# A change to a kernel

A Trainium2 kernel in Tile for eight cores. Each change is traced through the code before it is run; then its result is given, and at the end why.

## The inputs

From the reference program:

~~~python
kernel_name = 'mk_adj_resnorm_d2_adj_r2_957858'
~~~

The reference program's inputs, by name, type and shape, before any split over the cores:

~~~text
x: bfloat16 [16, 512, 512]
adj: bfloat16 [16, 512, 512]
L0_gnn_router_w: bfloat16 [512, 4]
L0_gnn_router_b: bfloat16 [4]
L0_gnn_expert_w: bfloat16 [4, 512, 512]
L0_gnn_bn_gamma: bfloat16 [4, 512]
L0_gnn_bn_beta: bfloat16 [4, 512]
L1_gnn_Wq: bfloat16 [512, 512]
L1_gnn_Wk: bfloat16 [512, 512]
L1_gnn_Wv: bfloat16 [512, 512]
L1_gnn_Wo: bfloat16 [512, 512]
~~~

## The kernel

This version passes the check below. Lines that stand in the diff are not repeated here, as marked.

~~~python
import contextlib
from collections import deque
import numpy as np
import concourse.bass as bass
from concourse import mybir
from concourse.kernels.custom_comms.operand import get_peer_info
from concourse.libnrt import ArmIdentity
F32 = mybir.dt.float32
BF16 = mybir.dt.bfloat16
I32 = mybir.dt.int32
AF = mybir.ActivationFunctionType
ALU = mybir.AluOpType
# ... lines 13 to 18 stand in the diff
T = 4
NE = 4
NH = 16
HD = 32
BN_EPS = 1e-5
LN_EPS = 1e-5
GROUPS = [list(range(8))]
def input_shard_spec():
    return {
        "x": (("core_a", "core_b", "hbm"), None, None),
        "adj": (("core_a", "core_b", "hbm"), None, None),
    }
def kernel(tc, ins, outs):
    nc = tc.nc
    x, adj, out = ins["x"], ins["adj"], outs[0]
    pid = nc.sync.partition_id()
    ident_np = np.eye(128, dtype=np.float32)
    sel_np = np.zeros((128, 16), np.float32)
    for p in range(16):
        sel_np[p, p % 8] = 1.0
    sel_np[0:8, 8] = 1.0
    sel_np[8:16, 9] = 1.0
    sel_np[:, 10:14] = np.arange(4)[None, :]
    ident_d = nc.inline_tensor(ident_np, "ident_f32")
    sel_d = nc.inline_tensor(sel_np, "sel_f32")
    pa_of = {}
    for k in range(128):
        a = ArmIdentity(k, n=128)
        pa_of[a.logical] = a.pa
    with contextlib.ExitStack() as st:
        cp = st.enter_context(tc.sbuf_pool(name="const", bufs=1))
        wp = st.enter_context(tc.sbuf_pool(name="work", bufs=1))
        pp = st.enter_context(tc.sbuf_pool(name="probs", bufs=2))
        sp = st.enter_context(tc.sbuf_pool(name="small", bufs=2))
        ps = st.enter_context(tc.psum_pool(name="ps", bufs=5))
        po = st.enter_context(tc.psum_pool(name="po", bufs=2))
        pf = st.enter_context(tc.psum_pool(name="pf", bufs=1))
        def bank(dt=F32):
            return ps.tile([128, 512 if dt == F32 else 1024], dt, name="s", tag="s")
        def olbank():
# ... lines 59 to 64 stand in the diff
        identf = cp.tile([128, 128], F32, name="identf")
        self32 = cp.tile([128, 16], F32, name="self32")
        rwb = cp.tile([128, T, NE], BF16, name="rwb")
# ... lines 68 to 82 stand in the diff
        nc.vector.memset(ones32[:], 1.0)
        eps = cp.tile([128, 1], F32, name="eps")
        nc.vector.memset(eps[:], LN_EPS)
        identb = cp.tile([128, 128], BF16, name="identb")
        nc.vector.tensor_copy(identb[:], identf[:])
        rwf = cp.tile([128, T, NE], F32, name="rwf")
        nc.vector.tensor_copy(rwf[:], rwb[:])
        def rsqrt_eps(dst, src):
            nc.scalar.activation(dst, src, AF.Ln, bias=eps[:])
            nc.scalar.activation(dst, dst, AF.Exp, scale=-0.5)
        xT = [wp.tile([128, T, N], BF16, name=f"xT{b}", tag=f"X{b}") for b in range(NB)]
        aT = [wp.tile([128, T, N], BF16, name=f"aT{b}", tag=f"D{b}") for b in range(NB)]
        eT = [wp.tile([128, T, N], BF16, name=f"eT{b}") for b in range(NB)]
        oT = [wp.tile([128, T, N], F32, name=f"oT{b}", tag=f"Z{b}") for b in range(NB)]
        tT = [wp.tile([128, T, N], BF16, name=f"tT{b}", tag=f"F{b}") for b in range(NB)]
        wsel = [wp.tile([128, T, D], BF16, name=f"wsel{b}", tag=f"C{b}") for b in range(NB)]
        ST = cp.tile([128, NB, T, 2], F32, name="ST")
        xs = cp.tile([128, NB, T], F32, name="xs")
        sc = cp.tile([128, NB, NE], F32, name="sc")
# ... lines 102 to 120 stand in the diff
                nc.tensor.matmul(
                    spm[:, 0:NE], lhsT=xs[:, b, h : h + 1].to_broadcast([128, 128]), rhs=rwf[:, h, :],
                    start=h == 0, stop=h == T - 1,
                )
            nc.vector.scalar_tensor_tensor(sc[:, b, :], spm[:, 0:NE], 1.0 / N, rbb[:], op0=ALU.mult, op1=ALU.add)
            mx = sp.tile([128, 1], F32, name="mx")
            nc.vector.tensor_reduce(mx[:], sc[:, b, :], axis=AX.X, op=ALU.max)
            pen = sp.tile([128, NE], F32, name="pen")
            nc.vector.tensor_scalar(pen[:], sc[:, b, :], mx[:], 4.0, op0=ALU.is_lt, op1=ALU.mult)
            nc.vector.tensor_tensor(pen[:], pen[:], iota, op=ALU.add)
            mi = sp.tile([128, 1], F32, name="mi")
            nc.vector.tensor_reduce(mi[:], pen[:], axis=AX.X, op=ALU.min)
            nc.vector.tensor_scalar_min(mi[:], mi[:], 3.0)
            nc.vector.tensor_copy(idx[:, b : b + 1], mi[:])
            nc.vector.tensor_scalar(oh[:, b, :], iota, mi[:], None, op0=ALU.is_equal)
            ev = nc.sync.value_load(idx[0:1, b : b + 1], min_val=0, max_val=NE - 1)
            nc.sync.dma_start(
                out=wsel[b][:],
                in_=ins["L0_gnn_expert_w"][bass.ds(ev, 1), :, :].rearrange("e (t p) k -> p (e t) k", p=128),
            )
        def agg(b):
            for h in range(T):
                tps = bank()
                for m in range(T):
                    nc.tensor.matmul(
                        tps[:], lhsT=xn[b][:, m, h * 128 : (h + 1) * 128], rhs=aT[b][:, m, :],
# ... lines 147 to 153 stand in the diff
                    nc.tensor.matmul(
                        ops[:], lhsT=wsel[b][:, h, k * 128 : (k + 1) * 128], rhs=tT[b][:, h, :],
                        start=h == 0, stop=h == T - 1,
                    )
                nc.scalar.activation(oT[b][:, k, :], ops[:], AF.Copy)
# ... lines 159 to 174 stand in the diff
        oha = cp.tile([16, 8, NE], F32, name="oha")
        with tc.collective(replica_groups=GROUPS, shared_outs=[oha[:]], sems=1) as cc:
# ... lines 177 to 185 stand in the diff
        sps = fbank()
        nc.tensor.transpose(sps[0:16, 0:128], ST[:].rearrange("p b t s -> p (b t s)"), identf[:])
        stm = cp.tile([16, 128], F32, name="stm")
        nc.vector.tensor_copy(stm[:], sps[0:16, 0:128])
        sta = cp.tile([16, 8, 128], F32, name="sta")
        with tc.collective(replica_groups=GROUPS, shared_outs=[sta[:]], sems=1) as cc:
# ... lines 192 to 223 stand in the diff
        for a in range(2):
            for b in range(NB):
                gtmp = sp.tile([128, T, NE], F32, name="gtmp")
                nc.vector.tensor_tensor(
                    gtmp[:],
                    gbT[:, a].rearrange("p e t -> p t e"),
                    oh[:, b, :].unsqueeze(1).to_broadcast([128, T, NE]),
                    op=ALU.mult,
                )
# ... lines 233 to 274 stand in the diff
        oTn = [wp.tile([128, T, N], BF16, name=f"oTn{b}", tag=["RWq", "RWk"][b]) for b in range(NB)]
        zT = [wp.tile([128, T, N], BF16, name=f"zT{b}", tag=f"F{b}") for b in range(NB)]
        zs = [wp.tile([128, T, N], BF16, name=f"zs{b}", tag=f"C{b}") for b in range(NB)]
        qT = [wp.tile([128, T, N], BF16, name=f"qT{b}", tag=f"A{b}") for b in range(NB)]
        kT = [wp.tile([128, T, N], BF16, name=f"kT{b}", tag=f"B{b}") for b in range(NB)]
        V = [wp.tile([128, T, D], BF16, name=f"V{b}", tag=f"D{b}") for b in range(NB)]
# ... lines 281 to 318 stand in the diff
            for k in range(T):
                nc.vector.tensor_tensor(zs[b][:, k, :], zT[b][:, k, :], rbc[b][:], op=ALU.mult)
        def qk_mm(b, d, w, f):
            for h in range(T):
                nc.tensor.matmul(
                    f[:], lhsT=wT[w][:, h, d * 128 : (d + 1) * 128], rhs=zT[b][:, h, :], start=h == 0, stop=h == T - 1
                )
        def qk_post(b, d, w, f):
            dst = qT if w == "Wq" else kT
            nc.vector.tensor_tensor(dst[b][:, d, :], f[:], rbc[b][:], op=ALU.mult)
        def v_mm(b, t, f):
            for h in range(T):
                nc.tensor.matmul(
                    f[:], lhsT=zT[b][:, h, t * 128 : (t + 1) * 128], rhs=wT["Wv"][:, h, :], start=h == 0, stop=h == T - 1
                )
        def v_post(b, t, f):
            nc.vector.tensor_scalar(V[b][:, t, :], f[:], rstd[b][:, t : t + 1], None, op0=ALU.mult)
        def wo_mm(b, t, f, ds=range(T), first=True, last=True):
            for d in ds:
                nc.tensor.matmul(
                    f[:], lhsT=oTn[b][:, d, t * 128 : (t + 1) * 128], rhs=wT["Wo"][:, d, :],
                    start=first and d == ds[0], stop=False if not last else d == ds[-1],
                )
        def res_mm(b, t, f):
            for k in range(T):
                nc.tensor.matmul(
# ... lines 345 to 359 stand in the diff
            recv = cc.sems[2 * b + half]
            g = G[b][half]
            t0 = 2 * half
            for arm in tc.SwitchCoreId([POOL], n=128):
                r = arm.logical % 8
                base = arm.logical - r
                root = pa_of[base]
                if r == 0:
                    total = 0
                    for s in range(1, 8):
                        total += get_peer_info(pa_of[base + s], root).peer_dma_mask.bit_count()
                    cc.wait_entry_barrier(synchronizes=[g[:]])
                    cc.wait_inc(recv, total, acquire=[g[:]])
                else:
                    info = get_peer_info(arm.pa, root)
                    cc.remote_dma(
                        g[:, r - 1].rearrange("p t c -> p (t c)"),
                        ob[b][:, t0 : t0 + 2, :].rearrange("p t c -> p (t c)"),
                        remote_sem=recv, pid=info.peer_pid, routing_id=info.peer_routing_id,
                        dma_engine_mask=info.peer_dma_mask,
                    )
            nc.sync.dma_start(out=outv[b, :, 0, t0 : t0 + 2], in_=ob[b][:, t0 : t0 + 2, :], cond=pid == 0)
# ... lines 382 to 399 stand in the diff
        def v_units(b):
            for t in range(T):
                unit(lambda f, t=t: v_mm(b, t, f), lambda f, t=t: v_post(b, t, f))
        def wo_units(b, half, cc):
            for t in (2 * half, 2 * half + 1):
# ... lines 405 to 415 stand in the diff
            b, half, q, mp = groups[g]
            n0 = half * 256
            tiles = [bank() for _ in range(4)]
            for mi in range(2):
                m = 2 * mp + mi
                for j in range(4):
                    nc.tensor.matmul(
                        tiles[j][:, mi * 256 : mi * 256 + 256],
                        lhsT=kT[b][32 * j : 32 * j + 32, q, m * 128 : (m + 1) * 128],
# ... lines 425 to 432 stand in the diff
                )
                if j % 2:
                    nc.vector.tensor_tensor(
                        p2[:, j - 1 : j + 1], p[:, j - 1 : j + 1],
# ... lines 437 to 442 stand in the diff
            if mp == 0:
                ols[g] = olbank()
            ol = ols[g - mp]
            p2 = p2s.pop(g)
            for mi in range(2):
                m = 2 * mp + mi
                for j in range(4):
                    h = 4 * q + j
                    nc.tensor.matmul(
                        ol[32 * j : 32 * j + 32, 0:256], lhsT=V[b][:, m, h * 32 : h * 32 + 32], rhs=p2[:, j, mi, :],
                        start=m == 0, stop=False,
                    )
                for j in range(4):
                    nc.tensor.matmul(
# ... lines 457 to 463 stand in the diff
                nc.vector.tensor_tensor(
                    oTn[b][:, q, half * 256 : half * 256 + 256], ol[:, 0:256], lr[:], op=ALU.mult
                )
        with tc.collective(
# ... lines 468 to 536 stand in the diff
~~~

## The check

Each version is built for the chip and then run in the instruction-level simulator with its race detector on. The run must end, and the outputs must be finite and agree with the reference within bounds. A version can fail by a data race, a semaphore race, a deadlock, NaN or inf, wrong values, a read of memory that it has not written, or a refusal by the build. The simulator fills memory that was never written with NaN and refuses most reads of bytes that still belong to an earlier tile. Tile gives a tile its slot at its first write; tiles of one tag take their slots in the order in which the code first writes them, while other ready work may be reordered; a deadlock over slots is found when the kernel is built.

## Change 1, to the kernel above

~~~diff
--- before.py
+++ after.py
@@ -13,6 +13,9 @@
 AX = mybir.AxisListType
 PE = mybir.EngineType.PE
 POOL = mybir.EngineType.Pool
+ACT = mybir.EngineType.Activation
+DVE = mybir.EngineType.DVE
+SP = mybir.EngineType.SP
 NB = 2
 N = 512
 D = 512
@@ -59,6 +62,7 @@
             return po.tile([128, 512], F32, name="ol", tag="ol")
         def fbank():
             return pf.tile([128, 512], F32, name="f", tag="f")
+        st.enter_context(tc.manual_schedule(engines={PE, ACT, DVE, SP}))
         nc.scalar.preload_act_table_set("natural_log_exp_and_others")
         xn = [wp.tile([128, T, D], BF16, name=f"xn{b}", tag=f"A{b}") for b in range(NB)]
         an = [wp.tile([128, T, N], BF16, name=f"an{b}", tag=f"B{b}") for b in range(NB)]
@@ -68,15 +72,30 @@
         rbb = cp.tile([128, NE], BF16, name="rbb")
         gb = cp.tile([32, 128], BF16, name="gb")
         wraw = {}
-        nc.gpsimd.dma_start(out=identf[:], in_=ident_d[:, :])
+        nc.scalar.dma_start(out=identf[:], in_=ident_d[:, :])
         for b in range(NB):
-            nc.sync.dma_start(out=xn[b][:], in_=x[b].rearrange("(t p) d -> p t d", p=128))
-            nc.scalar.dma_start(out=an[b][:], in_=adj[b].rearrange("(t p) m -> p t m", p=128))
-        nc.gpsimd.dma_start(out=rwb[:], in_=ins["L0_gnn_router_w"][:, :].rearrange("(t p) e -> p t e", p=128))
-        nc.gpsimd.dma_start(out=rbb[:], in_=ins["L0_gnn_router_b"][:].partition_broadcast(128))
+            xv = x[b].rearrange("(t p) d -> p t d", p=128)
+            av_ = adj[b].rearrange("(t p) m -> p t m", p=128)
+            if b == 0:
+                for i in range(2):
+                    nc.sync.dma_start(out=xn[b][:, 2 * i : 2 * i + 2, :], in_=xv[:, 2 * i : 2 * i + 2, :])
+                for i in range(2):
+                    nc.sync.dma_start(out=an[b][:, 2 * i : 2 * i + 2, :], in_=av_[:, 2 * i : 2 * i + 2, :])
+            else:
+                nc.sync.dma_start(out=xn[b][:], in_=xv)
+                nc.sync.dma_start(out=an[b][:], in_=av_)
+        nc.scalar.dma_start(out=rwb[:], in_=ins["L0_gnn_router_w"][:, :].rearrange("(t p) e -> p t e", p=128))
+        nc.scalar.dma_start(out=rbb[:], in_=ins["L0_gnn_router_b"][:].partition_broadcast(128))
         nc.gpsimd.dma_start(out=self32[:], in_=sel_d[:, :])
         nc.gpsimd.dma_start(out=gb[0:16, :], in_=ins["L0_gnn_bn_gamma"][:, :].rearrange("e (t k) -> (e t) k", k=128))
         nc.gpsimd.dma_start(out=gb[16:32, :], in_=ins["L0_gnn_bn_beta"][:, :].rearrange("e (t k) -> (e t) k", k=128))
+        warm = cp.tile([128, 512], BF16, name="warm")
+        nc.vector.memset(warm[:], 0.0)
+        def warm_pe(n):
+            w = olbank()
+            for _ in range(n):
+                nc.tensor.matmul(w[:], lhsT=warm[:, 0:128], rhs=warm[:], start=True, stop=True)
+        warm_pe(9)
         ones_f = cp.tile([128, 128], F32, name="ones_f")
         nc.vector.memset(ones_f[:], 1.0)
         ones32 = cp.tile([128, 32], BF16, name="ones32")
@@ -102,19 +121,22 @@
         oh = cp.tile([128, NB, NE], F32, name="oh")
         idx = cp.tile([128, NB], I32, name="idx")
         iota = self32[:, 10:14]
+        def transpose4(src, outs_, t_outer):
+            order = [(t, h) for t in range(T) for h in range(T)] if t_outer else [(t, h) for h in range(T) for t in range(T)]
+            for t, h in order:
+                nc.tensor.transpose(
+                    outs_[h][:, t * 128 : (t + 1) * 128], src[:, t, h * 128 : (h + 1) * 128], identb[:]
+                )
         def x_transpose(b):
+            tps = [bank(BF16) for _ in range(T)]
+            transpose4(xn[b], tps, b == 0)
             for h in range(T):
-                tp = bank(BF16)
-                for t in range(T):
-                    nc.tensor.transpose(tp[:, t * 128 : (t + 1) * 128], xn[b][:, t, h * 128 : (h + 1) * 128], identb[:])
-                nc.scalar.activation(xT[b][:, h, :], tp[:, 0:512], AF.Copy, accum_out=xs[:, b, h : h + 1])
+                nc.scalar.activation(xT[b][:, h, :], tps[h][:, 0:512], AF.Copy, accum_out=xs[:, b, h : h + 1])
         def adj_transpose(b):
+            tps = [bank(BF16) for _ in range(T)]
+            transpose4(an[b], tps, b == 0)
             for m in range(T):
-                tp = bank(BF16)
-                for t in range(T):
-                    nc.tensor.transpose(tp[:, t * 128 : (t + 1) * 128], an[b][:, t, m * 128 : (m + 1) * 128], identb[:])
-                nc.vector.tensor_copy(aT[b][:, m, :], tp[:, 0:512])
-                nc.scalar.activation(eT[b][:, m, :], tp[:, 0:512], AF.Exp, scale=2.0)
+                nc.vector.tensor_copy(aT[b][:, m, :], tps[m][:, 0:512])
         def route(b):
             spm = fbank()
             for h in range(T):
@@ -147,7 +169,7 @@
                         start=m == 0, stop=m == T - 1,
                     )
                 nc.vector.tensor_copy(tT[b][:, h, :], tps[:])
-        def expert(b):
+        def expert(b, extra_act=None, extra_dve=None):
             for k in range(T):
                 ops = bank()
                 for h in range(T):
@@ -159,16 +181,30 @@
                 bs = sp.tile([128, 6], F32, name="bs")
                 nc.vector.bn_stats(bs[:], oT[b][:, k, :])
                 nc.vector.bn_aggr(ST[:, b, k, :], bs[:])
+                if extra_act:
+                    extra_act(k)
+                if extra_dve:
+                    extra_dve(k)
+        rsw = {w: cp.tile([128, T], F32, name=f"rs{w}") for w in ("Wq", "Wk", "Wv")}
+        def row_mean(w, t):
+            junk = sp.tile([128, D], BF16, name="junk")
+            nc.scalar.activation(junk[:], wraw[w][:, t, :], AF.Copy, scale=1.0 / D, accum_out=rsw[w][:, t : t + 1])
+        def center(w):
+            for t in range(T):
+                nc.vector.tensor_scalar(wraw[w][:, t, :], wraw[w][:, t, :], rsw[w][:, t : t + 1], None, op0=ALU.subtract)
+        def load_w(w):
+            wraw[w] = wp.tile([128, T, D], BF16, name=f"raw{w}", tag=f"R{w}")
+            nc.sync.dma_start(out=wraw[w][:], in_=ins[f"L1_gnn_{w}"][:, :].rearrange("(t p) h -> p t h", p=128))
         x_transpose(0)
         adj_transpose(0)
         route(0)
         agg(0)
+        load_w("Wq")
         x_transpose(1)
         adj_transpose(1)
         route(1)
-        for w in ("Wq", "Wk", "Wv", "Wo"):
-            wraw[w] = wp.tile([128, T, D], BF16, name=f"raw{w}", tag=f"R{w}")
-            nc.sync.dma_start(out=wraw[w][:], in_=ins[f"L1_gnn_{w}"][:, :].rearrange("(t p) h -> p t h", p=128))
+        for w in ("Wk", "Wv", "Wo"):
+            load_w(w)
         ohs = cp.tile([16, NE], F32, name="ohs")
         nc.vector.tensor_scalar(ohs[:], oh[0:16, 0, :], self32[0:16, 8:9], None, op0=ALU.mult)
         nc.vector.scalar_tensor_tensor(ohs[:], oh[0:16, 1, :], self32[0:16, 9:10], ohs[:], op0=ALU.mult, op1=ALU.add)
@@ -177,9 +213,26 @@
             (recv,) = cc.sems
             inc = cc.remote_dma_broadcast_einops(oha[:], ohs[:], remote_sem=recv, repeat="R p f -> S p R f")
             cc.wait_inc(recv, inc, acquire=[oha[:]])
-        expert(0)
+        expert(0, extra_act=lambda k: row_mean("Wq", k))
+        for t in range(T):
+            row_mean("Wk", t)
         agg(1)
-        expert(1)
+        center("Wq")
+        center("Wk")
+        match = cp.tile([16, 8, NB], F32, name="match")
+        mtmp = cp.tile([16, 8, NB, NE], F32, name="mtmp")
+        for b in range(NB):
+            nc.vector.tensor_tensor(
+                mtmp[:, :, b, :], oha[:], oh[0:16, b, :].unsqueeze(1).to_broadcast([16, 8, NE]), op=ALU.mult
+            )
+        nc.vector.tensor_reduce(match[:], mtmp[:], axis=AX.X, op=ALU.add)
+        cps = olbank()
+        nc.tensor.matmul(
+            cps[:, 0:16], lhsT=ones_f[0:16, :], rhs=match[:].rearrange("p r b -> p (r b)"), start=True, stop=True
+        )
+        gps = bank(BF16)
+        nc.tensor.transpose(gps[:, 0:32], gb[:], identb[0:32, 0:32])
+        expert(1, extra_act=lambda k: row_mean("Wv", k))
         sq = cp.tile([128, NB, T], F32, name="sq")
         nc.vector.tensor_tensor(sq[:], ST[:, :, :, 0], ST[:, :, :, 0], op=ALU.mult)
         nc.vector.tensor_tensor(ST[:, :, :, 1], ST[:, :, :, 1], sq[:], op=ALU.add)
@@ -192,32 +245,21 @@
             (recv,) = cc.sems
             inc = cc.remote_dma_broadcast_einops(sta[:], stm[:], remote_sem=recv, repeat="R p f -> S p R f")
             cc.wait_inc(recv, inc, acquire=[sta[:]])
-        match = cp.tile([16, 8, NB], F32, name="match")
-        mtmp = cp.tile([16, 8, NB, NE], F32, name="mtmp")
-        for b in range(NB):
-            nc.vector.tensor_tensor(
-                mtmp[:, :, b, :], oha[:], oh[0:16, b, :].unsqueeze(1).to_broadcast([16, 8, NE]), op=ALU.mult
-            )
-        nc.vector.tensor_reduce(match[:], mtmp[:], axis=AX.X, op=ALU.add)
-        selm = cp.tile([16, 8, NB, 8], F32, name="selm")
-        for b in range(NB):
-            nc.vector.tensor_tensor(
-                selm[:, :, b, :],
-                match[:, :, b].unsqueeze(2).to_broadcast([16, 8, 8]),
-                self32[0:16, 0:8].unsqueeze(1).to_broadcast([16, 8, 8]),
-                op=ALU.mult,
-            )
-        cps = olbank()
-        nc.tensor.matmul(
-            cps[:, 0:16], lhsT=ones_f[0:16, :], rhs=match[:].rearrange("p r b -> p (r b)"), start=True, stop=True
-        )
+        center("Wv")
         cnt = cp.tile([128, NB], F32, name="cnt")
         nc.vector.tensor_reduce(cnt[:], cps[:, 0:16].rearrange("p (r b) -> p b r", b=NB), axis=AX.X, op=ALU.add)
         rcnt = cp.tile([128, NB], F32, name="rcnt")
         nc.vector.tensor_scalar(cnt[:], cnt[:], 0.125, 1.0 / N, op0=ALU.mult, op1=ALU.max)
         nc.vector.reciprocal(rcnt[:], cnt[:])
-        gps = bank(BF16)
-        nc.tensor.transpose(gps[:, 0:32], gb[:], identb[0:32, 0:32])
+        selm = cp.tile([16, 8, NB, 8], F32, name="selm")
+        for b in range(NB):
+            nc.vector.scalar_tensor_tensor(
+                selm[:, :, b, :],
+                match[:, :, b].unsqueeze(2).to_broadcast([16, 8, 8]),
+                rcnt[0:16, b : b + 1],
+                self32[0:16, 0:8].unsqueeze(1).to_broadcast([16, 8, 8]),
+                op0=ALU.mult, op1=ALU.mult,
+            )
         gbT = cp.tile([128, 2, NE, T], F32, name="gbT")
         nc.vector.tensor_copy(gbT[:], gps[:, 0:32].rearrange("p (a e t) -> p a e t", a=2, e=NE))
         gsel = cp.tile([128, 2, NB, T], F32, name="gsel")
@@ -233,42 +275,35 @@
                 nc.vector.tensor_reduce(gsel[:, a, b, :], gtmp[:], axis=AX.X, op=ALU.add)
         wT = {}
         for w in ("Wq", "Wk", "Wv", "Wo"):
-            src = wraw[w]
-            if w != "Wo":
-                rs = cp.tile([128, T], F32, name=f"rs{w}")
-                for t in range(T):
-                    junk = sp.tile([128, D], BF16, name="junk")
-                    nc.scalar.activation(junk[:], src[:, t, :], AF.Copy, scale=1.0 / D, accum_out=rs[:, t : t + 1])
-                for t in range(T):
-                    nc.vector.tensor_scalar(src[:, t, :], src[:, t, :], rs[:, t : t + 1], None, op0=ALU.subtract)
             wT[w] = wp.tile([128, T, D], BF16, name=f"wT{w}")
             for h in range(T):
                 tp = bank(BF16)
                 for t in range(T):
-                    nc.tensor.transpose(tp[:, t * 128 : (t + 1) * 128], src[:, t, h * 128 : (h + 1) * 128], identb[:])
-                if h % 2:
+                    nc.tensor.transpose(tp[:, t * 128 : (t + 1) * 128], wraw[w][:, t, h * 128 : (h + 1) * 128], identb[:])
+                if h == 1:
+                    nc.scalar.activation(wT[w][:, h, :], tp[:, 0:512], AF.Copy)
+                else:
                     nc.vector.tensor_copy(wT[w][:, h, :], tp[:, 0:512])
-                else:
-                    nc.scalar.activation(wT[w][:, h, :], tp[:, 0:512], AF.Copy)
+        for b in range(NB):
+            nc.scalar.activation(eT[b][:], aT[b][:], AF.Exp, scale=2.0)
         pst = fbank()
         for r in range(8):
             nc.tensor.matmul(
                 pst[:, 0:16], lhsT=sta[:, r, :], rhs=selm[:, r].rearrange("p b c -> p (b c)"),
                 start=r == 0, stop=r == 7,
             )
-        mv = cp.tile([128, NB, T, 2], F32, name="mv")
-        for b in range(NB):
-            nc.vector.tensor_scalar(
-                mv[:, b].rearrange("p t s -> p (t s)"), pst[:, b * 8 : b * 8 + 8], rcnt[:, b : b + 1], None, op0=ALU.mult
-            )
+        warm_pe(6)
+        mv = pst[:, 0:16].rearrange("p (b t s) -> p b t s", b=NB, s=2)
         m2 = cp.tile([128, NB, T], F32, name="m2")
-        nc.vector.tensor_tensor(m2[:], mv[:, :, :, 0], mv[:, :, :, 0], op=ALU.mult)
+        mean = cp.tile([128, NB, T], F32, name="mean")
+        nc.vector.tensor_copy(mean[:], mv[:, :, :, 0])
+        nc.vector.tensor_tensor(m2[:], mean[:], mean[:], op=ALU.mult)
         nc.vector.tensor_tensor(m2[:], mv[:, :, :, 1], m2[:], op=ALU.subtract)
         av = cp.tile([128, NB, T], F32, name="av")
         bv = cp.tile([128, NB, T], F32, name="bv")
         rsqrt_eps(av[:], m2[:])
         nc.vector.tensor_tensor(av[:], av[:], gsel[:, 0], op=ALU.mult)
-        nc.vector.tensor_tensor(bv[:], mv[:, :, :, 0], av[:], op=ALU.mult)
+        nc.vector.tensor_tensor(bv[:], mean[:], av[:], op=ALU.mult)
         nc.vector.tensor_tensor(bv[:], gsel[:, 1], bv[:], op=ALU.subtract)
         G = [[wp.tile([128, 7, 2, D], BF16, name=f"G{b}{h}") for h in range(2)] for b in range(NB)]
         ob = [wp.tile([128, T, D], BF16, name=f"ob{b}", tag=["RWv", "RWo"][b]) for b in range(NB)]
@@ -281,38 +316,37 @@
         rstd = [cp.tile([128, T], F32, name=f"rstd{b}") for b in range(NB)]
         rbc = [wp.tile([128, N], F32, name=f"rbc{b}") for b in range(NB)]
         zq = {}
-        def z_compute(b):
-            zq[b] = wp.tile([128, T, N], BF16, name=f"zq{b}", tag="zq")
-            for k in range(T):
-                y = sp.tile([128, N], BF16, name="y")
-                nc.scalar.activation(
-                    y[:], oT[b][:, k, :], AF.Relu, scale=av[:, b, k : k + 1], bias=bv[:, b, k : k + 1]
-                )
-                nc.vector.tensor_tensor(zT[b][:, k, :], y[:], xT[b][:, k, :], op=ALU.add)
-                nc.vector.tensor_tensor(zq[b][:, k, :], zT[b][:, k, :], zT[b][:, k, :], op=ALU.mult)
-        def stats_mm(b, f):
-            for t in range(T):
-                for i, src in enumerate((zT[b], zq[b])):
-                    for k in range(T):
+        def z_tile(b, k):
+            if k == 0:
+                zq[b] = wp.tile([128, T, N], BF16, name=f"zq{b}", tag="zq")
+            y = sp.tile([128, N], BF16, name="y")
+            nc.scalar.activation(y[:], oT[b][:, k, :], AF.Relu, scale=av[:, b, k : k + 1], bias=bv[:, b, k : k + 1])
+            nc.vector.tensor_tensor(zT[b][:, k, :], y[:], xT[b][:, k, :], op=ALU.add)
+            nc.vector.tensor_tensor(zq[b][:, k, :], zT[b][:, k, :], zT[b][:, k, :], op=ALU.mult)
+        def stats_mm(b, f, ks=range(T)):
+            for k in ks:
+                for t in range(T):
+                    for i, src in enumerate((zT[b], zq[b])):
                         nc.tensor.matmul(
                             f[:, 2 * t + i : 2 * t + i + 1], lhsT=src[:, k, t * 128 : (t + 1) * 128],
-                            rhs=ones32[:, 0:1], start=k == 0, stop=k == T - 1,
+                            rhs=ones32[:, 0:1], start=k == 0 and t == 0 and i == 0,
+                            stop=k == T - 1 and t == T - 1 and i == 1,
                         )
-        def stats_post(b, f):
-            mz = cp.tile([128, T, 2], F32, name=f"mz{b}")
+        mzs, vzs = {}, {}
+        def stats_dve(b, f):
+            mz = mzs[b] = cp.tile([128, T, 2], F32, name=f"mz{b}")
             nc.vector.tensor_scalar(mz[:].rearrange("p t i -> p (t i)"), f[:, 0 : 2 * T], 1.0 / D, None, op0=ALU.mult)
-            vz = cp.tile([128, T], F32, name=f"vz{b}")
+            vz = vzs[b] = cp.tile([128, T], F32, name=f"vz{b}")
             nc.vector.tensor_tensor(vz[:], mz[:, :, 0], mz[:, :, 0], op=ALU.mult)
             nc.vector.tensor_tensor(vz[:], mz[:, :, 1], vz[:], op=ALU.subtract)
-            rsqrt_eps(rstd[b][:], vz[:])
-        dgs = {}
-        def diag(b):
-            dgs[b] = cp.tile([128, T, 128], F32, name=f"dg{b}", tag="dg")
-            for t in range(T):
-                nc.vector.tensor_scalar(dgs[b][:, t, :], identf[:], rstd[b][:, t : t + 1], None, op0=ALU.mult)
+        def stats_act(b):
+            rsqrt_eps(rstd[b][:], vzs[b][:])
         def bcast_mm(b, f):
             for t in range(T):
-                nc.tensor.matmul(f[:, t * 128 : (t + 1) * 128], lhsT=ones_f[:], rhs=dgs[b][:, t, :], start=True, stop=True)
+                nc.tensor.matmul(
+                    f[:, t * 128 : (t + 1) * 128], lhsT=rstd[b][:, t : t + 1].to_broadcast([128, 128]), rhs=identf[:],
+                    start=True, stop=True,
+                )
         def bcast_post(b, f):
             nc.vector.tensor_copy(rbc[b][:], f[:])
         def zscale(b):
@@ -345,15 +379,19 @@
                     f[:, k * 128 : (k + 1) * 128], lhsT=zs[b][:, k, t * 128 : (t + 1) * 128], rhs=identb[:],
                     start=k == 0, stop=False,
                 )
-        def ln_post(b, t, f):
+        lnv = {}
+        def ln_dve(b, t, f):
             bs = sp.tile([128, 6], F32, name="lbs")
-            mvt = sp.tile([128, 2], F32, name="mvt")
+            mvt = lnv[b, t] = sp.tile([128, 3], F32, name="mvt")
             nc.vector.bn_stats(bs[:], f[:])
-            nc.vector.bn_aggr(mvt[:], bs[:])
-            rs = sp.tile([128, 1], F32, name="rs")
-            rsqrt_eps(rs[:], mvt[:, 1:2])
+            nc.vector.bn_aggr(mvt[:, 0:2], bs[:])
+        def ln_act(b, t):
+            mvt = lnv[b, t]
+            rsqrt_eps(mvt[:, 2:3], mvt[:, 1:2])
+        def ln_out(b, t, f):
+            mvt = lnv.pop((b, t))
             nc.vector.tensor_scalar(
-                ob[b][:, t, :], f[:], mvt[:, 0:1], rs[:], op0=ALU.subtract, op1=ALU.mult
+                ob[b][:, t, :], f[:], mvt[:, 0:1], mvt[:, 2:3], op0=ALU.subtract, op1=ALU.mult
             )
         outv = out[:, :, :].rearrange("(r b) (t p) c -> b p r t c", b=NB, p=128)
         def send(b, half, cc):
@@ -382,18 +420,34 @@
             for r in range(1, 8):
                 nc.sync.dma_start(out=outv[b, :, r, t0 : t0 + 2], in_=g[:, r - 1], cond=pid == 0)
         units = deque()
-        late = deque()
-        def unit(mm, post):
-            units.append((mm, post))
-        def run_unit():
+        stage = {}
+        def unit(mm, dve, act=None, dve2=None, after=None):
+            units.append((mm, dve, act, dve2, after))
+        def run_pe(g):
+            if stage.get("busy", -1) >= g:
+                return
             if units:
-                mm, post = units.popleft()
+                mm, dve, act, dve2, after = units.popleft()
                 f = fbank()
                 mm(f)
-                late.append(lambda: post(f))
-        def run_late():
-            while late:
-                late.popleft()()
+                stage[g + 1, "dve"] = [(dve, f)]
+                if act:
+                    stage[g + 1, "act"] = act
+                    stage["busy"] = g + 1
+                if dve2:
+                    stage[g + 2, "dve"] = [(dve2, f)]
+                if after:
+                    stage[g + 2, "after"] = after
+        def run_dve(g):
+            for fn, f in stage.pop((g, "dve"), []):
+                fn(f)
+            fn = stage.pop((g, "after"), None)
+            if fn:
+                fn()
+        def run_act(g):
+            fn = stage.pop((g, "act"), None)
+            if fn:
+                fn()
         def qk_units(b, d):
             for w in ("Wk", "Wq"):
                 unit(lambda f, w=w: qk_mm(b, d, w, f), lambda f, w=w: qk_post(b, d, w, f))
@@ -405,11 +459,10 @@
                 def mm(f, t=t):
                     res_mm(b, t, f)
                     wo_mm(b, t, f, first=False)
-                def post(f, t=t):
-                    ln_post(b, t, f)
-                    if t % 2:
-                        send(b, half, cc)
-                unit(mm, post)
+                unit(
+                    mm, lambda f, t=t: ln_dve(b, t, f), lambda t=t: ln_act(b, t), lambda f, t=t: ln_out(b, t, f),
+                    (lambda: send(b, half, cc)) if t % 2 else None,
+                )
         groups = [(b, half, q, mp) for b in range(NB) for half in range(2) for q in range(T) for mp in range(2)]
         p2s, ols = {}, {}
         def scores(g):
@@ -425,8 +478,8 @@
                         rhs=qT[b][32 * j : 32 * j + 32, q, n0 : n0 + 256],
                         start=True, stop=True,
                     )
-            p = pp.tile([128, 4, 2, 256], BF16, name="p")
-            p2 = pp.tile([128, 4, 2, 256], BF16, name="p2")
+            p = pp.tile([128, 4, 2, 256], BF16, name="p", bufs=2)
+            p2 = pp.tile([128, 4, 2, 256], BF16, name="p2", bufs=3)
             for j in range(4):
                 nc.scalar.activation(
                     p[:, j], tiles[j][:].rearrange("p (a n) -> p a n", a=2), AF.Exp, scale=float(D) ** -0.5
@@ -437,6 +490,8 @@
                         eT[b][:, 2 * mp : 2 * mp + 2, n0 : n0 + 256].unsqueeze(1).to_broadcast([128, 2, 2, 256]),
                         op=ALU.mult,
                     )
+                if j == 1:
+                    run_dve(g)
             p2s[g] = p2
         def pv(g):
             b, half, q, mp = groups[g]
@@ -457,7 +512,10 @@
                         ol[32 * j : 32 * j + 32, 256:512], lhsT=ones32[:], rhs=p2[:, j, mi, :],
                         start=False, stop=m == T - 1,
                     )
+        def normalize(g):
+            b, half, q, mp = groups[g]
             if mp == 1:
+                ol = ols.pop(g - 1)
                 lr = sp.tile([128, 256], F32, name="lr")
                 nc.scalar.activation(lr[:], ol[:, 256:512], AF.Ln)
                 nc.scalar.activation(lr[:], lr[:], AF.Exp, scale=-1.0)
@@ -468,69 +526,72 @@
             replica_groups=GROUPS, shared_outs=[G[b][h][:] for b in range(NB) for h in range(2)], sems=4,
             alternate_barrier_sems=True,
         ) as cc:
-            z_compute(0)
-            f = fbank()
-            stats_mm(0, f)
-            stats_post(0, f)
-            diag(0)
-            fk = olbank()
-            qk_mm(0, 0, "Wk", fk)
-            fq = olbank()
-            qk_mm(0, 0, "Wq", fq)
+            fk, fq, f = olbank(), olbank(), fbank()
+            for k in range(T):
+                z_tile(0, k)
+                for w, dst in (("Wk", fk), ("Wq", fq)):
+                    nc.tensor.matmul(dst[:], lhsT=wT[w][:, k, 0:128], rhs=zT[0][:, k, :], start=k == 0, stop=k == T - 1)
+                stats_mm(0, f, [k])
+            stats_dve(0, f)
+            stats_act(0)
             fv = []
             for t in range(T):
                 fv.append(bank())
                 v_mm(0, t, fv[t])
-                if t == 0:
-                    f = fbank()
-                    bcast_mm(0, f)
-                    bcast_post(0, f)
+                if t == 1:
+                    fb = bank()
+                    bcast_mm(0, fb)
+            bcast_post(0, fb)
             qk_post(0, 0, "Wk", fk)
             qk_post(0, 0, "Wq", fq)
             for t in range(T):
                 v_post(0, t, fv[t])
-            z_compute(1)
-            zscale(0)
+            for k in range(T):
+                z_tile(1, k)
             for d in range(1, T):
                 qk_units(0, d)
-            def stats_unit():
-                def post(f):
-                    stats_post(1, f)
-                    diag(1)
-                unit(lambda f: stats_mm(1, f), post)
-                def post2(f):
-                    bcast_post(1, f)
-                    zscale(1)
-                unit(lambda f: bcast_mm(1, f), post2)
-            stats_unit()
+            unit(lambda f: stats_mm(1, f), lambda f: stats_dve(1, f), lambda: stats_act(1))
+            unit(lambda f: bcast_mm(1, f), lambda f: bcast_post(1, f))
             v_units(1)
             qk_units(1, 0)
-            for g in range(len(groups)):
-                b, half, q, mp = groups[g]
-                if g % 8 == 2 and g >= 8:
+            last = len(groups) - 1
+            for g in range(last + 1):
+                if g % 8 == 3 and g >= 8:
                     blk = g // 8 - 1
+                    if blk == 0:
+                        zscale(0)
+                    if blk == 1:
+                        zscale(1)
                     wo_units(blk // 2, blk % 2, cc)
-                if g == 12:
+                if g == 13:
                     for d in range(1, T):
                         qk_units(1, d)
-                run_late()
                 scores(g)
-                run_unit()
-                if g:
-                    pv(g - 1)
-            g = len(groups) - 1
-            while units:
-                run_late()
-                run_unit()
-            run_late()
+                run_act(g)
+                if g >= 2:
+                    pv(g - 2)
+                run_pe(g)
+                if g >= 2:
+                    normalize(g - 2)
+            g = last + 1
+            pv(last - 1)
+            while units or (g, "dve") in stage:
+                run_dve(g)
+                run_act(g)
+                run_pe(g)
+                g += 1
             tails = {}
             for t in (2, 3):
                 tails[t] = bank()
                 res_mm(1, t, tails[t])
                 wo_mm(1, t, tails[t], ds=range(0, 3), first=False, last=False)
-            pv(g)
+            pv(last)
+            normalize(last)
             for t in (2, 3):
                 wo_mm(1, t, tails[t], ds=range(3, 4), first=False)
+                ln_dve(1, t, tails[t])
             for t in (2, 3):
-                ln_post(1, t, tails[t])
+                ln_act(1, t)
+            for t in (2, 3):
+                ln_out(1, t, tails[t])
             send(1, 1, cc)
~~~

### Trace

1. The diff, in order.
   - Engine names are added, and `tc.manual_schedule(engines={PE, ACT, DVE, SP})` keeps those four queues in code order.
   - Loads change queue and are split. `warm` (1 KiB) and `warm_pe` are new, using tag `ol`.
   - The transposes hold four `bank(BF16)` tiles at a time. `eT` is now computed later, from `aT`.
   - Row means and centring move into `expert` and around it. `load_w("Wq")` moves earlier.
   - `match`, `cps` and `gps` move ahead of `expert(1)`. `selm` now carries `rcnt`, and `mv` becomes a view of PSUM `pst`.
   - `z_tile` is interleaved with q/k and `stats_mm`, which now has a single `start`. `dgs` goes away.
   - The layer-norm steps are split over `ln_dve`, `ln_act` and `ln_out`, with `mvt` three wide.
   - `late` is replaced by `stage`, `run_pe`, `run_dve` and `run_act`. `p2` gets three buffers, `run_dve(g)` sits inside `scores`, `normalize` is split off, and the main loop and tail are rewritten.

2. Could the transposes run out of banks? `x_transpose` holds 4 of 5 `s` slots, and `adj_transpose` needs 4 more. Its second tile waits for the first ACT copy of `xT`, whose inputs PE has already queued. ACT and DVE wait for nothing issued later, so the slots drain.

3. `gps` takes one `s` slot before `expert(1)`, which still has four. Its reader, the `gbT` copy, comes after `center("Wv")` on DVE and before any `wT` copy. `center("Wv")` needs only the ACT row means from `expert(1)`. No cycle appears. Before the main loop, tag `ol` is used in turn by warm, `cps`, warm, `fk` and `fq`, with every earlier user finished in queue order.

4. Is the rescaling equal? `rcnt` is the same on every partition, because `cps` comes from an all-ones `ones_f[0:16, :]`. Multiplying `selm` by `rcnt[0:16, b]` therefore scales `pst` as the removed `mv` product did. `nc.vector.tensor_tensor(m2[:], mv[:, :, :, 1], m2[:], ...)` has only one PSUM tensor input, as the Trainium skill's PSUM page requires.

5. `stats_mm` sets `start` only at k=0, t=0, i=0. The PSUM page of the Trainium skill says that a first matmul clears the written-bits of the whole bank over its quadrants. Columns 1 to 7 at k=0 then overwrite, and k=1 to 3 add. One group per `f` bank is sound.

6. Space, since two 4 KiB-class tiles change.
   - `work`: 72 KiB (A, B, X, D, eT, Z, F, C) + 16 (R) + 16 (wT) + 56 (G) + 4 (rbc) + 4 (zq) = 168 KiB = 172032 B.
   - `probs`: 2×4096 + 3×4096 = 20480 B.
   - `const`: about 9092 B. `small`: about 6440 B.
   - The sum is about 208044 B against about 208 KiB, which leaves some 4.8 KB for rounding. It fits.

7. The `p2` ring: at trip g, `scores(g)` writes p2(g) while p2(g-1) and p2(g-2) are live. p2(g-3) was last read by `pv(g-3)`, issued in trip g-1. Three buffers suffice. `normalize` pops `ols[g-1]` at mp=1, which is the key `pv` used at mp=0.

8. Can `stage` entries overwrite each other or exhaust the single `f` slot? A unit with `act` at g sets `busy` to g+1, so the next unit comes at g+2. Its `dve2` runs in `scores(g+2)`, before `run_pe(g+2)`. A plain unit at g is drained by `run_dve(g+1)`, before `run_pe(g+1)`. Keys do not collide, and `f` is free each time.

9. Does each unit's result arrive before `scores` reads it? The groups run with q outside mp, so g=0 and g=1 are q=0, and g=2 is (b=0, half=0, q=1, mp=0). Before the loop, only `qk_post(0, 0, "Wk", fk)` and `qk_post(0, 0, "Wq", fq)` fill kT[0] and qT[0], at d=0. The rest comes from `for d in range(1, T): qk_units(0, d)`, queued as Wk d=1, Wq d=1, Wk d=2, and so on.
   - Trip 0: `scores(0)` finds no stage entry. `run_pe(0)` issues Wk d=1 and sets stage[1,"dve"].
   - Trip 1: `scores(1)` runs the Wk post through `run_dve(1)`. `run_pe(1)` issues Wq d=1 and sets stage[2,"dve"].
   - Trip 2: `scores(2)` first issues all its matmuls, with `rhs=qT[b][32 * j : 32 * j + 32, q, n0 : n0 + 256]` at q=1. Only later, in the exp loop, does `if j == 1: run_dve(g)` write qT[0][:, 1, :].

   The read therefore precedes the write in the code. In the removed text, `run_late()` stood before `scores(g)` and emitted that post first. Nothing else in the new loop calls `run_dve` ahead of the matmuls.

10. Could Tile repair the order? It derives dependencies from accesses already traced, so this read finds no writer of the q=1 slice. The later `qk_post` becomes a write after that read, and DVE waits for the PE. PE is also held in code order. The read thus gets bytes never written under `qT0`. Tag `A0` previously held `xn[0]`, so those bytes still belong to the earlier tile.

11. A later place shows the same fault.
    - Six q/k units run at g=0 to 5, stats at 6, broadcast at 8, v at 9 to 12, and q/k (1,0) at 13 and 14.
    - The two `wo` units queued at g=11 take g=15 and 17, each blocking the next trip.
    - Wk (1,1) therefore runs at g=19 and is written at g=20, while group 18 (b=1, q=1) already reads kT[1][:, 1] at g=18.

    The read at g=2 still comes first.

12. Weighing: no deadlock, race or illegal operand appeared in the places examined. The missing qT slice at group 2 is certain on every schedule, because PE order and the trace order are fixed. Stale xn values would be finite and give wrong numbers if unchecked, but the check refuses bytes of an earlier tile at the read itself. The forecast is a failure by reading unwritten data, at the first score matmul of group 2.

Verdict before the run: it reads memory that it has not written, or goes out of bounds (chance of passing: 4 in 100).

### Result

The version read memory that it had not written, or went out of bounds.

~~~text
concourse.bass_interp.WorkerFailure: Worker process crashed during simulation: 1 (exit code 1), 2 (exit code 1), 3 (exit code 1), 4 (exit code 1), 5 (exit code 1), 6 (exit code 1), 7 (exit code 1), 8 (exit code 1)
Worker 1 raised RuntimeError: Attempt to read data for sbuf tensor qT0_690 (id: 107) accessed memory that's potentially conflicting with
- xn0_120 (line 67, id: 6)
(The other workers' errors are in this exception's `raised`, and on stderr.)
~~~

## Trying a fix

Steps 9 and 10 found it: qT0_690 is qT[0], read at q=1 by group 2, and xn0_120 is xn[0], the earlier holder of tag A0. The same slip sits at step 11's place; one early unit and queueing qk_units(1, d) before wo_units supply both orders.

~~~diff
--- before.py
+++ after.py
@@ -425,5 +425,5 @@
             units.append((mm, dve, act, dve2, after))
         def run_pe(g):
-            if stage.get("busy", -1) >= g:
+            if stage.get("busy", -2) >= g:
                 return
             if units:
@@ -556,4 +556,5 @@
             qk_units(1, 0)
             last = len(groups) - 1
+            run_pe(-1)
             for g in range(last + 1):
                 if g % 8 == 3 and g >= 8:
@@ -564,5 +565,5 @@
                         zscale(1)
                     wo_units(blk // 2, blk % 2, cc)
-                if g == 13:
+                if g == 10:
                     for d in range(1, T):
                         qk_units(1, d)
~~~

The posts for b=0, d=1 to 3 now end in trips 1, 3 and 5, before groups 2, 4 and 6. For b=1 they end in trips 16, 18 and 20, before groups 18, 20 and 22. The wo units run at 20, 22, 24, 26, 28 and 30, after their oTn slices. The f slot is still drained before each unit, and no space is added. A hidden second fault in this large change is the main risk. Chance of passing: 82 in 100.

The patched version passed the check.

The run confirms that the patched order passes; the patched version was not run on a chip. The patch cures the fault and keeps `run_dve(g)` inside `scores`. It gives up two placements: the first Wk unit is issued ahead of `scores(0)`, not behind it, and the first two `wo` units run at 20 and 22, not at 15 and 17. `if g == 10:` was not run alone, so the run does not prove the need for it.

## Why change 1 failed

The rule that decides is the check's refusal of bytes that still belong to an earlier tile. In the kernel before the change, `run_late()` stood before `scores(g)` and emitted each waiting post ahead of the matmuls that read it.

A chip would be harmed: the read is traced first, so the later write waits for it, and the scores would use `xn0` data (not run).

The trace in hindsight. The forecast of the trace was right. Step 9 decided it, by running trips 0 to 2 by hand; step 10 gave the earlier holder of the slot. Step 6's "two 4 KiB-class tiles change" is false: `p2` gains one 4096 B slot and `dg` (2048 B) goes. Its totals recount correctly, to 208044 B.

Step 11's later fault recounts too (not run alone). It is not the next one: the Wq posts for d=2 and d=3 of b=0 are emitted inside `scores(4)` and `scores(6)`, after the matmuls of groups 4 and 6 that read those slices, which the trace leaves out (not run alone). The patched version has none of these: for b=0 the Wq posts land in trips 1, 3 and 5. For b=1 the d=1 units run at g=14 and 15, with the last post in `scores(16)`.

Steps 1 and 10 assume that `manual_schedule` keeps code order, which no printed line shows. The failing run settles only the first read. The pass covers steps 2 to 8 as far as the patched version keeps their lines, for its result and not for each argument.

To carry over. When a software pipeline's post-processing moves from before a stage to inside it, tabulate for each trip which call writes each slice and which matmul reads it, including the first trips and any queue entries that block others.
